# A change to a kernel

A Trainium2 kernel in Tile. Each change is traced through the code before it is run; then its result is given, and at the end why.

## The inputs

From the reference program:

~~~python
kernel_name = 'mk_adaln_d1_jaxref_r4_47b42b'
~~~

The reference program's inputs, by name, type and shape:

~~~text
L0_attn_input_: float32 [4, 512, 512]
L0_attn_in_proj_w: float32 [3136, 512]
L0_attn_conv1d_weight: float32 [2048, 1, 4]
L0_attn_conv1d_bias: float32 [2048]
L0_attn_z_bias: float32 [1024]
L0_attn_D: float32 [64]
L0_attn_out_proj_w: float32 [512, 1024]
L0_ffn_weight: float32 [512, 512]
L0_ffn_bias: float32 [512]
L0_c: float32 [4, 512]
L0_wmod: float32 [512, 3072]
~~~

## The kernel

This version passes the check below.

~~~python
from contextlib import ExitStack
from functools import partial
import numpy as np
import concourse.bass as bass
import concourse.tile as tile
from concourse import mybir
from concourse._compat import with_exitstack
from concourse.masks import make_identity
F32 = mybir.dt.float32
AF = mybir.ActivationFunctionType
ALU = mybir.AluOpType
AX = mybir.AxisListType
PSUM = bass.MemoryType.PSUM
P = 128
B, L, DM = 4, 512, 512
DI, NS, NG, NH = 1024, 64, 8, 64
HD = DI // NH
HPG = NH // NG
KS = 4
NCONV = DI + 2 * NG * NS
PROJ = NCONV + DI + NH
CH = 128
T = 256
NHALF = B * L // T
HPB = L // T
NK = DM // P
NKI = DI // P
EPS = 1e-5
SERIES = [1.0 / k for k in range(17, 1, -2)]
@with_exitstack
def adaln_mamba_block(
    ctx: ExitStack,
    tc: tile.TileContext,
    x: bass.AP,
    w_inT: bass.AP,
    conv_w: bass.AP,
    conv_b: bass.AP,
    z_b: bass.AP,
    d_skip: bass.AP,
    w_outT: bass.AP,
    ffn_w: bass.AP,
    ffn_b: bass.AP,
    cT: bass.AP,
    w_mod: bass.AP,
    out: bass.AP,
):
    nc = tc.nc
    mm = nc.tensor.matmul
    def bc(ap, n):
        return ap.unsqueeze(2).to_broadcast([ap.shape[0], ap.shape[1], n])
    def bc_mid(ap, n):
        return ap.unsqueeze(1).to_broadcast([ap.shape[0], n, ap.shape[1]])
    keep = ctx.enter_context(tc.tile_pool(name="keep", bufs=1))
    dram = ctx.enter_context(tc.tile_pool(name="dram", bufs=1, space=bass.MemoryType.DRAM))
    ps = ctx.enter_context(tc.tile_pool(name="ps", bufs=5, space=PSUM))
    wk = ctx.enter_context(tc.tile_pool(name="wk", bufs=2))
    xs_of = {}
    def load_x(h):
        tiles = []
        for j in range(2):
            xt = wk.tile([P, DM], F32, tag="xa", name=f"x_{h}_{j}", bufs=3)
            nc.sync.dma_start(xt, x[h * T + j * CH : h * T + (j + 1) * CH, :])
            tiles.append(xt)
        xs_of[h] = tiles
    load_x(0)
    ident = keep.tile([P, P], F32, name="ident")
    make_identity(nc, ident)
    ones = keep.tile([P, P], F32, name="ones")
    nc.gpsimd.memset(ones, 1.0)
    cum = keep.tile([P, 2, P], F32, name="cum")
    mid, upto = cum[:, 0, :], cum[:, 1, :]
    nc.gpsimd.affine_select(
        out=upto, in_=ones, compare_op=ALU.is_ge, fill=0.0, base=0,
        pattern=[[1, P]], channel_multiplier=-1,
    )
    after = keep.tile([P, P], F32, name="after")
    nc.gpsimd.affine_select(
        out=after, in_=ones, compare_op=ALU.is_gt, fill=0.0, base=0,
        pattern=[[-1, P]], channel_multiplier=1,
    )
    nc.vector.tensor_sub(mid, upto, upto[:, CH // 2 - 1 : CH // 2].to_broadcast([P, P]))
    mhalf = keep.tile([P, 2], F32, name="mhalf")
    nc.gpsimd.memset(mhalf, -0.5)
    NXP = 4
    xpads = []
    for i in range(NXP):
        xp = keep.tile([P, 2, 2 * HPG * 2 * HD], F32, name=f"xpad{i}")
        nc.gpsimd.memset(xp, 0.0)
        xpads.append(xp)
    NE = 4
    decays = []
    for i in range(NE):
        et = keep.tile([P, HPG, CH], F32, name=f"decay{i}")
        nc.gpsimd.memset(et[CH // 2 :, :, 0 : CH // 2], 0.0)
        decays.append(et)
    bgy = ctx.enter_context(tc.tile_pool(name="bgy", bufs=1, space=PSUM))
    gy = bgy.tile([P, 12, CH], F32, name="gy")
    cw = keep.tile([P, NCONV // P, KS], F32, name="cw")
    nc.sync.dma_start(cw, conv_w)
    cb = keep.tile([P, NCONV // P], F32, name="cb")
    nc.sync.dma_start(cb, conv_b)
    zb = keep.tile([P, NKI], F32, name="zb")
    nc.sync.dma_start(zb, z_b)
    dsk = keep.tile([P, NH], F32, name="dsk")
    nc.sync.dma_start(dsk, d_skip.partition_broadcast(P))
    nc.vector.tensor_scalar(cw, cw, 0.5, None, ALU.mult)
    nc.vector.tensor_scalar(cb, cb, 0.5, None, ALU.mult)
    nc.vector.tensor_scalar(zb, zb, 0.5, None, ALU.mult)
    win = keep.tile([P, NK, PROJ], F32, name="win")
    wout = keep.tile([P, NKI, DM], F32, name="wout")
    bwT = keep.tile([P, NK, DM], F32, name="bwT")
    modT = keep.tile([P, 4, NK, B], F32, name="modT")
    gate_d = dram.tile([B, 3, DM], F32, name="gate_d")
    sums_d = dram.tile([NHALF, 2, NH, CH], F32, name="sums_d")
    e_d = dram.tile([NHALF, NH, 2, CH], F32, name="e_d")
    r_d = dram.tile([NHALF, NH, 2, CH], F32, name="r_d")
    w_in_v = w_inT.rearrange("(k p) e -> p k e", p=P)
    def load_win(lo, hi):
        nc.sync.dma_start(win[:, :, lo:hi], w_in_v[:, :, lo:hi])
    ct = keep.tile([P, NK, B], F32, name="ct")
    nc.sync.dma_start(ct, cT)
    wm_v = w_mod.rearrange("(k p) e -> p k e", p=P)
    wms = {}
    def load_wm(t6):
        for k in range(NK):
            wms[t6, k] = wk.tile([P, DM], F32, tag="z", name=f"wm{t6}_{k}", bufs=6)
            nc.sync.dma_start(wms[t6, k], wm_v[:, k, t6 * DM : (t6 + 1) * DM])
    load_wm(1)
    load_win(NCONV + DI, PROJ)
    load_win(DI, DI + NS * NG // 2)
    load_win(DI + NS * NG, NCONV - NS * NG // 2)
    load_win(0, DI // 2)
    sc = keep.tile([P, NK, B], F32, name="sc")
    th0 = keep.tile([P, NK, B], F32, name="th0")
    nc.vector.tensor_scalar(sc, ct, 0.5, None, ALU.mult)
    nc.scalar.activation(th0, sc, AF.Tanh)
    nc.vector.scalar_tensor_tensor(sc, th0, 1.0, sc, ALU.add, ALU.mult)
    def mod_row(t6):
        pg = ps.tile([B, DM], F32, tag="mm", name=f"pg{t6}")
        for k in range(NK):
            mm(pg, sc[:, k, :], wms[t6, k], start=(k == 0), stop=(k == NK - 1))
        return pg
    def mod_cols(t6, slot):
        pg = mod_row(t6)
        row = wk.tile([B, DM], F32, tag="h2", name=f"row{t6}")
        nc.vector.tensor_scalar(row, pg, 1.0 if t6 in (1, 4) else 0.0, None, ALU.add)
        pm = ps.tile([P, NK, B], F32, tag="mm", name=f"pm{t6}")
        for dt in range(NK):
            nc.tensor.transpose(pm[:, dt, :], row[:, dt * P : (dt + 1) * P], ident[:B, :B])
        nc.vector.tensor_copy(modT[:, slot], pm)
    def gate_row(t6, res):
        pg = mod_row(t6)
        g = wk.tile([B, DM], F32, tag="t", name=f"g{t6}", bufs=1)
        sg = wk.tile([B, DM], F32, tag="h2", name=f"sg{t6}")
        ab = wk.tile([B, DM], F32, tag="h2", name=f"ab{t6}")
        nc.vector.tensor_copy(g, pg)
        nc.vector.tensor_scalar(sg, g, 0.0, 2.0, ALU.is_ge, ALU.mult)
        nc.vector.scalar_tensor_tensor(ab, g, -1.0, g, ALU.mult, ALU.max)
        nc.vector.tensor_scalar(ab, ab, 0.25, None, ALU.max)
        nc.vector.scalar_tensor_tensor(res, sg, -1.0, ab, ALU.add, ALU.mult)
    def gates_out():
        grow = wk.tile([B, 3, DM], F32, tag="gates", name="grow", bufs=1)
        brow = wk.tile([B, DM], F32, tag="th", name="brow")
        nc.sync.dma_start(brow, ffn_b.partition_broadcast(B))
        load_wm(2)
        gate_row(2, grow[:, 0, :])
        load_wm(5)
        gate_row(5, grow[:, 1, :])
        nc.vector.tensor_mul(grow[:, 2, :], grow[:, 1, :], brow)
        nc.sync.dma_start(gate_d, grow)
    def late_mod():
        load_wm(4)
        mod_cols(4, 3)
        load_wm(3)
        mod_cols(3, 2)
        nc.sync.dma_start(wout, w_outT.rearrange("(k p) e -> p k e", p=P))
    def signs(o):
        fw = wk.tile([P, DM], F32, tag="h2", name=f"fw{o}")
        nc.sync.dma_start(fw, ffn_w[o * P : (o + 1) * P, :])
        alpha = wk.tile([P, 1], F32, tag="rs1", name=f"alpha{o}")
        nc.vector.tensor_reduce(alpha, fw, AX.X, ALU.add, apply_absolute_value=True)
        nc.vector.tensor_scalar(alpha, alpha, 1.0 / DM, None, ALU.mult)
        sw = wk.tile([P, DM], F32, tag="t", name=f"sw{o}", bufs=1)
        nc.vector.tensor_scalar(sw, fw, 0.0, 2.0, ALU.is_ge, ALU.mult)
        nc.vector.tensor_scalar(sw, sw, -1.0, alpha, ALU.add, ALU.mult)
        nc.vector.tensor_sub(sw, sw, fw)
        nc.vector.tensor_add(sw, sw, fw)
        pt = ps.tile([P, NK, P], F32, tag="mm", name=f"pbw{o}")
        for i in range(NK):
            nc.tensor.transpose(pt[:, i, :], sw[:, i * P : (i + 1) * P], ident)
        nc.scalar.copy(bwT[:, :, o * P : (o + 1) * P], pt)
    mod_cols(1, 1)
    load_wm(0)
    mod_cols(0, 0)
    load_win(DI + NS * NG // 2, DI + NS * NG)
    load_win(NCONV - NS * NG // 2, NCONV)
    load_win(DI // 2, DI)
    load_win(NCONV, NCONV + DI // 2)
    load_win(NCONV + DI // 2, NCONV + DI)
    def layer_norm(tiles, name, into=None):
        n = len(tiles)
        st = wk.tile([P, n, 6], F32, tag=f"st{n}", name=f"st_{name}")
        mv = wk.tile([P, n, 2], F32, tag=f"mv{n}", name=f"mv_{name}")
        rs = wk.tile([P, n], F32, tag=f"rs{n}", name=f"rs_{name}")
        for j, t in enumerate(tiles):
            nc.vector.bn_stats(st[:, j, :], t)
            nc.vector.bn_aggr(mv[:, j, :], st[:, j, :])
        nc.vector.tensor_scalar(rs, mv[:, :, 1], EPS, None, ALU.add)
        nc.gpsimd.tensor_tensor(rs, rs, mhalf[:, :n], ALU.pow)
        for j, t in enumerate(tiles):
            nc.vector.tensor_scalar(
                into[j], t, mv[:, j, 0:1], rs[:, j : j + 1], ALU.subtract, ALU.mult
            )
    H = [dict(B={}, C={}, xt={}, xs={}, bt={}, z={}) for _ in range(NHALF)]
    def f_norm(h):
        H[h]["xn"] = xs_of.pop(h)
        layer_norm(H[h]["xn"], f"a{h}", H[h]["xn"])
    def f_hT(h):
        b = h // HPB
        hT = wk.tile([P, NK, KS - 1 + T], F32, tag="hT", name=f"hT_{h}")
        if h % HPB == 0:
            nc.gpsimd.memset(hT[:, :, 0 : KS - 1], 0.0)
        else:
            nc.gpsimd.tensor_copy(hT[:, :, 0 : KS - 1], H[h - 1]["hT"][:, :, T:])
        for d2 in range(NK // 2):
            pt = ps.tile([P, 2, T], F32, tag="mm", name=f"phT_{h}_{d2}")
            for q in range(2):
                dt = 2 * d2 + q
                for j in range(2):
                    nc.tensor.transpose(
                        pt[:, q, j * CH : (j + 1) * CH], H[h]["xn"][j][:, dt * P : (dt + 1) * P], ident
                    )
            for q in range(2):
                dt = 2 * d2 + q
                nc.scalar.activation(
                    hT[:, dt, KS - 1 :], pt[:, q, :], AF.Identity,
                    bias=modT[:, 0, dt, b : b + 1], scale=modT[:, 1, dt, b : b + 1],
                )
        H[h]["hT"] = hT
    def f_dt(h):
        hT = H[h]["hT"]
        W = 2 * NH
        def small(tag, bufs=1):
            return wk.tile([P, W], F32, tag=tag, name=f"{tag}_{h}", bufs=bufs)
        pa = ps.tile([P, W], F32, tag="mm", name=f"pa_{h}")
        for c in range(2):
            for k in range(NK):
                mm(pa[:, c * NH : (c + 1) * NH], hT[:, k, KS - 1 + c * CH : KS - 1 + (c + 1) * CH],
                   win[:, k, NCONV + DI :], start=(k == 0), stop=(k == NK - 1))
        u, r, s, q, acc, relu = (small(n) for n in ("du", "dr", "ds", "dq", "da", "dl"))
        nc.vector.tensor_scalar(relu, pa, 0.0, None, ALU.max)
        nc.scalar.activation(u, pa, AF.Abs)
        nc.scalar.activation(u, u, AF.Exp, scale=-1.0)
        nc.vector.tensor_scalar(r, u, 2.0, None, ALU.add)
        nc.vector.reciprocal(r, r)
        nc.vector.tensor_mul(s, u, r)
        nc.vector.tensor_mul(q, s, s)
        nc.vector.tensor_scalar(acc, q, SERIES[0], None, ALU.mult)
        for cf in SERIES[1:]:
            nc.vector.scalar_tensor_tensor(acc, acc, cf, q, ALU.add, ALU.mult)
        nc.vector.scalar_tensor_tensor(acc, acc, 1.0, s, ALU.add, ALU.mult)
        nc.vector.scalar_tensor_tensor(acc, acc, 2.0, relu, ALU.mult, ALU.add)
        ndt = small("ndt", 2)
        nc.vector.tensor_scalar(ndt, acc, -1.0, None, ALU.mult)
        drdt = small("drdt")
        nc.vector.reciprocal(r, acc)
        nc.vector.tensor_mul(
            drdt.rearrange("p (c h) -> p c h", c=2), r.rearrange("p (c h) -> p c h", c=2), bc_mid(dsk, 2)
        )
        H[h].update(ndt=ndt, drdt=drdt)
    def f_sums(h):
        W = 2 * NH
        ndt, drdt = H[h]["ndt"], H[h]["drdt"]
        with tc.issue_after(H[h]["last"]):
            f_sums_products(h, W, ndt, drdt)
    def f_sums_products(h, W, ndt, drdt):
        pe = ps.tile([P, 2, W], F32, tag="mm", name=f"pe_{h}")
        mm(pe[:, 0, :], after, ndt, start=True, stop=True)
        mm(pe[:, 1, :], ones, ndt, start=True, stop=True)
        ed = wk.tile([P, W], F32, tag="ed", name=f"ed_{h}")
        nc.scalar.activation(ed, pe[:, 0, :], AF.Exp)
        dec = wk.tile([P, NG, HPG], F32, tag="dec", name=f"dec_{h}")
        for r in range(2):
            part = slice(r * NS, (r + 1) * NS)
            nc.scalar.activation(
                dec[part], pe[part, 1, :].rearrange("p (j r h) -> p j r h", r=2, h=HPG)[:, :, r, :], AF.Exp
            )
        pc = ps.tile([NH, 2, 2, CH], F32, tag="mm", name=f"pc_{h}")
        for c in range(2):
            mm(pc[:, c], ndt[:, c * NH : (c + 1) * NH], cum, start=True, stop=True)
        sh = wk.tile([NH, 2, CH], F32, tag="hd", name=f"sh_{h}")
        nc.vector.tensor_copy(sh, pc[:, :, 0, :])
        nc.sync.dma_start(sums_d[h].rearrange("c h s -> h c s"), sh)
        es = wk.tile([NH, 2, CH], F32, tag="hd", name=f"es_{h}")
        nc.scalar.activation(es, pc[:, :, 1, :], AF.Exp)
        nc.sync.dma_start(e_d[h], es)
        pn = ps.tile([P, W], F32, tag="mm", name=f"pn_{h}")
        for c in range(2):
            nc.tensor.transpose(pn[:, c * NH : (c + 1) * NH], sh[:, c, :], ident[:NH, :NH])
        st = wk.tile([P, W], F32, tag="st", name=f"st_{h}")
        nc.vector.tensor_scalar(st, pn, -1.0, None, ALU.mult)
        pr = ps.tile([NH, 2, CH], F32, tag="mm", name=f"pr_{h}")
        for c in range(2):
            nc.tensor.transpose(pr[:, c, :], drdt[:, c * NH : (c + 1) * NH], ident)
        rh = wk.tile([NH, 2, CH], F32, tag="hd", name=f"rh_{h}")
        nc.vector.tensor_copy(rh, pr)
        nc.sync.dma_start(r_d[h], rh)
        H[h].update(ed=ed, dec=dec, st=st)
    def proj(pm, h, col, lo):
        for k in range(NK):
            last = mm(pm, win[:, k, col : col + P], H[h]["hT"][:, k, lo:], start=(k == 0), stop=(k == NK - 1))
        return last.ins
    def conv_pair(h, t0, name, dst=None):
        u = wk.tile([P, 2, T], F32, tag="u", name=f"u_{name}_{h}", bufs=3)
        for j in range(2):
            t = t0 + j
            pm = ps.tile([P, KS - 1 + T], F32, tag="mm", name=f"pp_{name}{j}_{h}")
            H[h]["last"] = proj(pm, h, t * P, 0)
            nc.scalar.activation(
                u[:, j, :], pm[:, KS - 1 :], AF.Identity, bias=cb[:, t : t + 1], scale=cw[:, t, KS - 1 : KS]
            )
            for k in range(KS - 1):
                nc.vector.scalar_tensor_tensor(
                    u[:, j, :], pm[:, k : k + T], cw[:, t, k : k + 1], u[:, j, :], ALU.mult, ALU.add
                )
        th = wk.tile([P, 2, T], F32, tag="th", name=f"th_{name}_{h}")
        nc.scalar.activation(th, u, AF.Tanh)
        nc.vector.scalar_tensor_tensor(u if dst is None else dst, th, 1.0, u, ALU.add, ALU.mult)
        return u
    def to_tokens(src, name):
        pt = ps.tile([P, 2, 2, P], F32, tag="mm", name=f"pt_{name}")
        for c in range(2):
            for j in range(2):
                nc.tensor.transpose(pt[:, c, j, :], src[:, j, c * CH : (c + 1) * CH], ident)
        return pt
    def f_B(h, q):
        t = wk.tile([P, 2, T], F32, tag="B", name=f"B_{h}_{q}", bufs=3)
        conv_pair(h, DI // P + 2 * q, f"B{q}", t)
        H[h]["B"][q] = t
    def f_C(h, q):
        t = wk.tile([P, 2, T], F32, tag="C", name=f"C_{h}_{q}", bufs=3)
        conv_pair(h, (DI + NG * NS) // P + 2 * q, f"C{q}", t)
        H[h]["C"][q] = t
    def f_Bt(h, q):
        pt = to_tokens(H[h]["B"][q], f"bt_{h}_{q}")
        dst = wk.tile([P, 2, 2, P], F32, tag="bt", name=f"bt_{h}_{q}", bufs=3)
        nc.scalar.copy(dst, pt)
        H[h]["bt"][q] = dst
    def f_x(h, j):
        H[h]["xc"] = conv_pair(h, 2 * j, f"x{j}")
    def f_xt(h, j):
        xc = H[h].pop("xc")
        pt = to_tokens(xc, f"xt_{h}_{j}")
        xp = xpads[(4 * h + j) % NXP]
        nc.scalar.copy(
            xp.rearrange("p c (i q e) -> p (c i) q e", q=4, e=HD)[:, :, 0:4:3, :],
            pt.rearrange("p c j (i q e) -> p (c j i) q e", q=2, e=HD),
        )
        H[h]["xt"][j] = xp
        rr = wk.tile([P, 2, T], F32, tag="rr", name=f"rr_{h}_{j}")
        for r in range(2):
            lo = (2 * j + r) * HPG
            nc.sync.dma_start(
                rr[:, r, :],
                r_d[h, lo : lo + HPG].rearrange("h c s -> h (c s)").unsqueeze(1).to_broadcast([HPG, HD, T]),
            )
        xs = wk.tile([P, 2, T], F32, tag="xs", name=f"xs_{h}_{j}", bufs=4)
        nc.gpsimd.tensor_tensor(xs, xc, rr, ALU.mult)
        H[h]["xs"][j] = xs
    def f_z(h, j):
        pm = ps.tile([P, 2, T], F32, tag="mm", name=f"pp_z{j}_{h}")
        for q in range(2):
            proj(pm[:, q, :], h, NCONV + (2 * j + q) * P, KS - 1)
        u = wk.tile([P, 2, T], F32, tag="u", name=f"uz_{h}_{j}", bufs=3)
        for q in range(2):
            nc.scalar.activation(
                u[:, q, :], pm[:, q, :], AF.Identity, bias=zb[:, 2 * j + q : 2 * j + q + 1], scale=0.5
            )
        th = wk.tile([P, 2, T], F32, tag="th", name=f"thz_{h}_{j}")
        nc.scalar.activation(th, u, AF.Tanh)
        z = wk.tile([P, 2, T], F32, tag="z", name=f"z_{h}_{j}", bufs=6)
        nc.vector.scalar_tensor_tensor(z, th, 1.0, u, ALU.add, ALU.mult)
        H[h]["z"][j] = z
    NP = NG // 2
    HPP = 2 * HPG
    states = {}
    U0, U1 = {}, {}
    n_decay = [0]
    def is_first(h, c):
        return h % HPB == 0 and c == 0
    def stage0(h, c, gp):
        n = f"{h}_{c}_{gp}"
        ets = []
        for r in range(2):
            et = decays[n_decay[0] % NE]
            n_decay[0] += 1
            lo = (2 * gp + r) * HPG
            src = sums_d[h, c, lo : lo + HPG, :]
            mid_z = CH // 2
            nc.sync.dma_start(
                et[0:mid_z].rearrange("p h s -> p (h s)"),
                src.rearrange("h s -> (h s)").partition_broadcast(mid_z),
            )
            nc.sync.dma_start(et[mid_z:, :, mid_z:], src[:, mid_z:].partition_broadcast(mid_z))
            ets.append(et)
        e = None
        if not is_first(h, c):
            e = wk.tile([P, 2, CH], F32, tag="e", name=f"e_{n}")
            for r in range(2):
                lo = (2 * gp + r) * HPG
                nc.sync.dma_start(
                    e[:, r, :],
                    e_d[h, lo : lo + HPG, c, :].unsqueeze(1).to_broadcast([HPG, HD, CH]),
                )
        U0[h, c, gp] = (ets, e)
    def glued(products):
        first = products[0]()
        with tc.issue_after(first.ins), tc.high_priority(offset=1000):
            for product in products[1:]:
                product()
    def by_rows(places, h, c, gp, stationary):
        return [
            partial(
                mm, gy[:, places[r], :], stationary[part],
                H[h]["C"][gp // 2][part, gp % 2, c * CH : (c + 1) * CH], start=True, stop=True,
            )
            for r, part in enumerate((slice(0, NS), slice(NS, P)))
        ]
    def state_out(h, c, gp):
        k = (h % HPB) * 2 + c
        return by_rows((3, 4), h, c, gp, states[h // HPB, k][:, gp, :]) if k > 0 else []
    def b_times_c(h, c, gp):
        return by_rows((8, 7), h, c, gp, H[h]["B"][gp // 2][:, gp % 2, c * CH : (c + 1) * CH])
    def stage1(h, c, gp):
        n = f"{h}_{c}_{gp}"
        ets, e = U0.pop((h, c, gp))
        gm = wk.tile([P, 2, CH], F32, tag="gm", name=f"gm_{n}", bufs=3)
        nc.vector.tensor_mul(gm, gy[:, 7:9, :], bc_mid(upto, 2))
        hd0 = c * NH + gp * HPP
        for r in range(2):
            for i in range(HPG):
                hd = hd0 + r * HPG + i
                nc.scalar.activation(
                    ets[r][:, i, :], ets[r][:, i, :], AF.Exp, bias=H[h]["st"][:, hd : hd + 1]
                )
            nc.vector.scalar_tensor_tensor(
                ets[r], ets[r], 1.0, bc_mid(gm[:, 1 - r, :], HPG), ALU.min, ALU.mult
            )
        U1[h, c, gp] = (ets, e)
    def stage2(h, c, gp):
        n = f"{h}_{c}_{gp}"
        k = (h % HPB) * 2 + c
        b = h // HPB
        ets, e = U1.pop((h, c, gp))
        hd0 = c * NH + gp * HPP
        xp = H[h]["xt"][gp][:, c, :]
        xg = xp.rearrange("p (j q e) -> p j q e", q=4, e=HD)[:, :, 0:4:3, :]
        def by_head(v):
            return v.rearrange("p (j q) -> p j q", q=2).unsqueeze(3).to_broadcast([P, HPG, 2, HD])
        py = gy[:, 0:2, :]
        for r in range(2):
            glued([
                partial(
                    mm, py[32 * j : 32 * j + 32, r, :],
                    xp[:, r * 2 * P + 32 * (2 * j + q) : r * 2 * P + 32 * (2 * j + q) + 32],
                    ets[r][:, 2 * j + q, :], start=(q == 0), stop=(q == 1),
                )
                for q in range(2) for j in range(HPG // 2)
            ])
        cs = slice(c * CH, (c + 1) * CH)
        zg = H[h]["z"][gp][:, :, cs]
        xs = H[h]["xs"][gp][:, :, cs]
        t = wk.tile([P, 2, CH], F32, tag="gm", name=f"yt_{n}", bufs=3)
        if k > 0:
            nc.vector.tensor_mul(t, gy[:, 3:5, :], e)
            nc.vector.tensor_add(t, py, t)
            nc.gpsimd.tensor_add(t, t, xs)
        else:
            nc.vector.tensor_add(t, py, xs)
        nc.gpsimd.tensor_mul(zg, t, zg)
        if k < HPB * 2 - 1:
            if gp == 0:
                states[b, k + 1] = wk.tile([P, NP, P], F32, tag="S", name=f"S_{b}_{k + 1}")
            new = states[b, k + 1][:, gp, :]
            xd = wk.tile([P, HPG, 2, HD], F32, tag="xd", name=f"xd_{n}")
            nc.gpsimd.tensor_tensor(xd, xg, by_head(H[h]["ed"][:, hd0 : hd0 + HPP]), ALU.mult)
            xd2 = xd.rearrange("p j q e -> p (j q e)")
            pst = gy[:, 9 + (c * NP + gp) % 2, :]
            bt = H[h]["bt"][gp // 2][:, c, gp % 2, :]
            for r in range(2):
                mm(pst[r * NS : (r + 1) * NS, :], bt[:, r * NS : (r + 1) * NS], xd2[:, r * P : (r + 1) * P],
                   start=True, stop=True)
            if k == 0:
                nc.vector.tensor_copy(new, pst)
            else:
                nc.gpsimd.tensor_tensor(
                    new.rearrange("p (h e) -> p h e", e=HD),
                    states[b, k][:, gp, :].rearrange("p (h e) -> p h e", e=HD),
                    bc(H[h]["dec"][:, c * NP + gp, :], HD), ALU.mult,
                )
                nc.vector.tensor_add(new, new, pst)
    gates = {}
    def load_gates(b):
        gt = wk.tile([P, 3, DM], F32, tag="gates", name=f"gates_{b}", bufs=1)
        nc.sync.dma_start(gt, gate_d[b].partition_broadcast(P))
        gates[b] = gt
    tails = {}
    def load_res(h, c):
        xr = wk.tile([P, DM], F32, tag="xa", name=f"xr_{h}_{c}", bufs=3)
        nc.sync.dma_start(xr, x[h * T + c * CH : h * T + (c + 1) * CH, :])
        tails[h, c] = xr
    def tail1(h, c):
        b = h // HPB
        x2 = tails[h, c]
        po = ps.tile([P, DM], F32, tag="mm", name=f"po_{h}_{c}")
        for g in range(NKI):
            mm(po, H[h]["z"][g // 2][:, g % 2, c * CH : (c + 1) * CH], wout[:, g, :],
               start=(g == 0), stop=(g == NKI - 1))
        t = wk.tile([P, DM], F32, tag="t", name=f"t_{h}_{c}", bufs=1)
        nc.vector.tensor_mul(t, po, gates[b][:, 0, :])
        nc.vector.tensor_add(x2, x2, t)
        layer_norm([x2], f"f{h}_{c}", [t])
        nc.gpsimd.tensor_add(x2, x2, gates[b][:, 2, :])
        tails[h, c] = (x2, t)
    def tail2(h, c):
        b = h // HPB
        x2, xn = tails[h, c]
        pt = ps.tile([P, NK, CH], F32, tag="mm", name=f"ph2_{h}_{c}")
        h2 = wk.tile([P, NK, CH], F32, tag="h2", name=f"h2_{h}_{c}")
        for dt in range(NK):
            nc.tensor.transpose(pt[:, dt, :], xn[:, dt * P : (dt + 1) * P], ident)
        for dt in range(NK):
            nc.scalar.activation(
                h2[:, dt, :], pt[:, dt, :], AF.Identity,
                bias=modT[:, 2, dt, b : b + 1], scale=modT[:, 3, dt, b : b + 1],
            )
        tails[h, c] = (x2, h2)
    def tail3(h, c):
        b = h // HPB
        x2, h2 = tails.pop((h, c))
        pf = ps.tile([P, DM], F32, tag="mm", name=f"pf_{h}_{c}")
        for k in range(NK):
            mm(pf, h2[:, k, :], bwT[:, k, :], start=(k == 0), stop=(k == NK - 1))
        o = wk.tile([P, DM], F32, tag="h2", name=f"o_{h}_{c}")
        nc.vector.tensor_mul(o, pf, gates[b][:, 1, :])
        nc.vector.tensor_add(o, o, x2)
        nc.sync.dma_start(out[h * T + c * CH : h * T + (c + 1) * CH, :], o)
    FRONT = [
        (1, load_x, ()), (2, f_norm, ()), (3, f_hT, ()), (3, f_dt, ()),
        (4, f_B, (0,)), (4, f_C, (0,)), (4, f_sums, ()), (4, f_Bt, (0,)),
        (5, f_x, (0,)), (5, f_xt, (0,)), (5, f_x, (1,)), (6, f_xt, (1,)),
        (6, f_B, (1,)), (6, f_C, (1,)), (6, f_Bt, (1,)),
        (7, f_x, (2,)), (7, f_xt, (2,)), (7, f_x, (3,)), (8, f_xt, (3,)), (8, f_z, (0,)),
    ]
    NU = 2 * NP
    steps = {}
    def at(step, f, *args):
        steps.setdefault(step, []).append((f, args))
    for h in range(NHALF):
        for step, f, args in FRONT:
            if h == 0 and f is load_x:
                continue
            at(max(-1, (h - 1) * NU + step), f, h, *args)
        for j in range(1, NP):
            at(h * NU + j - 1, f_z, h, j)
        if h % HPB == 0:
            at(h * NU + 3, load_gates, h // HPB)
        for c in range(2):
            end = h * NU + (c + 1) * NP
            at(end - 1, load_res, h, c)
            at(end, tail1, h, c)
            at(end + 1, tail2, h, c)
            at(end + 2, tail3, h, c)
    at(-1, gates_out)
    at(-1, late_mod)
    for o in range(NK):
        at(o // 2, signs, o)
    units = [(h, c, gp) for h in range(NHALF) for c in range(2) for gp in range(NP)]
    for step in range(-1, max(steps) + 1):
        for f, args in steps.get(step, []):
            f(*args)
        new = units[step + 2 : step + 3] if step >= 0 else units[0:2]
        if step < 0:
            for unit in new:
                glued(b_times_c(*unit))
                stage0(*unit)
                stage1(*unit)
        elif step < len(units):
            products = state_out(*units[step])
            for unit in new:
                products += b_times_c(*unit)
            if products:
                glued(products)
            stage2(*units[step])
            for unit in new:
                stage0(*unit)
                stage1(*unit)
_OUT = ((B, L, DM), np.float32)
def kernel(
    L0_attn_input_, L0_attn_in_proj_w, L0_attn_conv1d_weight, L0_attn_conv1d_bias, L0_attn_z_bias,
    L0_attn_D, L0_attn_out_proj_w, L0_ffn_weight, L0_ffn_bias, L0_c, L0_wmod,
):
    import concourse.bacc as bacc
    from concourse.bass_utils import run_bass_kernel_spmd
    def cols(v):
        v = np.asarray(v)
        v = v.reshape(v.shape[0] // P, P, *v.shape[1:])
        return np.ascontiguousarray(v.swapaxes(0, 1))
    ins = {
        "x": np.ascontiguousarray(np.asarray(L0_attn_input_).reshape(B * L, DM)),
        "w_inT": np.ascontiguousarray(np.asarray(L0_attn_in_proj_w).T),
        "conv_w": cols(np.asarray(L0_attn_conv1d_weight).reshape(NCONV, KS)),
        "conv_b": cols(L0_attn_conv1d_bias),
        "z_b": cols(L0_attn_z_bias),
        "d_skip": np.ascontiguousarray(L0_attn_D),
        "w_outT": np.ascontiguousarray(np.asarray(L0_attn_out_proj_w).T),
        "ffn_w": np.ascontiguousarray(L0_ffn_weight),
        "ffn_b": np.ascontiguousarray(L0_ffn_bias),
        "cT": cols(np.asarray(L0_c).T),
        "w_mod": np.ascontiguousarray(L0_wmod),
    }
    nc = bacc.Bacc("TRN2", target_bir_lowering=False, num_devices=1)
    aps = [
        nc.dram_tensor(f"in_{k}", v.shape, mybir.dt.from_np(v.dtype), kind="ExternalInput").ap()
        for k, v in ins.items()
    ]
    shape, dtype = _OUT
    res = nc.dram_tensor("res", (B * L, DM), mybir.dt.from_np(np.dtype(dtype)), kind="ExternalOutput").ap()
    with tile.TileContext(nc) as tc:
        adaln_mamba_block(tc, *aps, res)
    r = run_bass_kernel_spmd(nc, [{f"in_{k}": v for k, v in ins.items()}], core_ids=[0])
    return r.results[0]["res"].reshape(shape)
~~~

## The check

Each version is built for the chip and then run in the instruction-level simulator with its race detector on. The run must end, and the outputs must be finite and agree with the reference within bounds. A version can fail by a data race, a semaphore race, a deadlock, NaN or inf, wrong values, a read of memory that it has not written, or a refusal by the build. The simulator fills memory that was never written with NaN and refuses most reads of bytes that still belong to an earlier tile. Tile gives a tile its slot at its first write; tiles of one tag take their slots in the order in which the code first writes them, while other ready work may be reordered; a deadlock over slots is found when the kernel is built.

## Change 1, to the kernel above

~~~diff
--- before.py
+++ after.py
@@ -93,8 +93,6 @@
         et = keep.tile([P, HPG, CH], F32, name=f"decay{i}")
         nc.gpsimd.memset(et[CH // 2 :, :, 0 : CH // 2], 0.0)
         decays.append(et)
-    bgy = ctx.enter_context(tc.tile_pool(name="bgy", bufs=1, space=PSUM))
-    gy = bgy.tile([P, 12, CH], F32, name="gy")
     cw = keep.tile([P, NCONV // P, KS], F32, name="cw")
     nc.sync.dma_start(cw, conv_w)
     cb = keep.tile([P, NCONV // P], F32, name="cb")
@@ -270,10 +268,7 @@
         H[h].update(ndt=ndt, drdt=drdt)
     def f_sums(h):
         W = 2 * NH
-        ndt, drdt = H[h]["ndt"], H[h]["drdt"]
-        with tc.issue_after(H[h]["last"]):
-            f_sums_products(h, W, ndt, drdt)
-    def f_sums_products(h, W, ndt, drdt):
+        ndt = H[h]["ndt"]
         pe = ps.tile([P, 2, W], F32, tag="mm", name=f"pe_{h}")
         mm(pe[:, 0, :], after, ndt, start=True, stop=True)
         mm(pe[:, 1, :], ones, ndt, start=True, stop=True)
@@ -294,6 +289,10 @@
         es = wk.tile([NH, 2, CH], F32, tag="hd", name=f"es_{h}")
         nc.scalar.activation(es, pc[:, :, 1, :], AF.Exp)
         nc.sync.dma_start(e_d[h], es)
+        H[h].update(ed=ed, dec=dec, sh=sh)
+    def f_turned_sums(h):
+        W = 2 * NH
+        sh, drdt = H[h]["sh"], H[h]["drdt"]
         pn = ps.tile([P, W], F32, tag="mm", name=f"pn_{h}")
         for c in range(2):
             nc.tensor.transpose(pn[:, c * NH : (c + 1) * NH], sh[:, c, :], ident[:NH, :NH])
@@ -305,7 +304,7 @@
         rh = wk.tile([NH, 2, CH], F32, tag="hd", name=f"rh_{h}")
         nc.vector.tensor_copy(rh, pr)
         nc.sync.dma_start(r_d[h], rh)
-        H[h].update(ed=ed, dec=dec, st=st)
+        H[h].update(st=st)
     def proj(pm, h, col, lo):
         for k in range(NK):
             last = mm(pm, win[:, k, col : col + P], H[h]["hT"][:, k, lo:], start=(k == 0), stop=(k == NK - 1))
@@ -347,9 +346,9 @@
         nc.scalar.copy(dst, pt)
         H[h]["bt"][q] = dst
     def f_x(h, j):
-        H[h]["xc"] = conv_pair(h, 2 * j, f"x{j}")
+        H[h]["xc", j] = conv_pair(h, 2 * j, f"x{j}")
     def f_xt(h, j):
-        xc = H[h].pop("xc")
+        xc = H[h].pop(("xc", j))
         pt = to_tokens(xc, f"xt_{h}_{j}")
         xp = xpads[(4 * h + j) % NXP]
         nc.scalar.copy(
@@ -370,7 +369,7 @@
     def f_z(h, j):
         pm = ps.tile([P, 2, T], F32, tag="mm", name=f"pp_z{j}_{h}")
         for q in range(2):
-            proj(pm[:, q, :], h, NCONV + (2 * j + q) * P, KS - 1)
+            H[h]["last"] = proj(pm[:, q, :], h, NCONV + (2 * j + q) * P, KS - 1)
         u = wk.tile([P, 2, T], F32, tag="u", name=f"uz_{h}_{j}", bufs=3)
         for q in range(2):
             nc.scalar.activation(
@@ -384,7 +383,7 @@
     NP = NG // 2
     HPP = 2 * HPG
     states = {}
-    U0, U1 = {}, {}
+    U0, U1, G = {}, {}, {}
     n_decay = [0]
     def is_first(h, c):
         return h % HPB == 0 and c == 0
@@ -418,24 +417,33 @@
         with tc.issue_after(first.ins), tc.high_priority(offset=1000):
             for product in products[1:]:
                 product()
-    def by_rows(places, h, c, gp, stationary):
+    def by_rows(gy, slot, h, c, gp, stationary):
         return [
             partial(
-                mm, gy[:, places[r], :], stationary[part],
+                mm, gy[:, r, slot, :], stationary[part],
                 H[h]["C"][gp // 2][part, gp % 2, c * CH : (c + 1) * CH], start=True, stop=True,
             )
             for r, part in enumerate((slice(0, NS), slice(NS, P)))
         ]
-    def state_out(h, c, gp):
-        k = (h % HPB) * 2 + c
-        return by_rows((3, 4), h, c, gp, states[h // HPB, k][:, gp, :]) if k > 0 else []
-    def b_times_c(h, c, gp):
-        return by_rows((8, 7), h, c, gp, H[h]["B"][gp // 2][:, gp % 2, c * CH : (c + 1) * CH])
+    def burst(old, new):
+        gy = ps.tile([P, 2, 4, CH], F32, tag="gy", bufs=1, name="gy_" + "_".join(map(str, old or new)))
+        products = []
+        if old is not None:
+            h, c, gp = old
+            k = (h % HPB) * 2 + c
+            if k > 0:
+                products += by_rows(gy, 1, h, c, gp, states[h // HPB, k][:, gp, :])
+                G[old, 1] = gy
+        if new is not None:
+            h, c, gp = new
+            products += by_rows(gy, 0, h, c, gp, H[h]["B"][gp // 2][:, gp % 2, c * CH : (c + 1) * CH])
+            G[new, 0] = gy
+        glued(products)
     def stage1(h, c, gp):
         n = f"{h}_{c}_{gp}"
         ets, e = U0.pop((h, c, gp))
         gm = wk.tile([P, 2, CH], F32, tag="gm", name=f"gm_{n}", bufs=3)
-        nc.vector.tensor_mul(gm, gy[:, 7:9, :], bc_mid(upto, 2))
+        nc.vector.tensor_mul(gm, G.pop(((h, c, gp), 0))[:, :, 0, :], bc_mid(upto, 2))
         hd0 = c * NH + gp * HPP
         for r in range(2):
             for i in range(HPG):
@@ -444,7 +452,7 @@
                     ets[r][:, i, :], ets[r][:, i, :], AF.Exp, bias=H[h]["st"][:, hd : hd + 1]
                 )
             nc.vector.scalar_tensor_tensor(
-                ets[r], ets[r], 1.0, bc_mid(gm[:, 1 - r, :], HPG), ALU.min, ALU.mult
+                ets[r], ets[r], 1.0, bc_mid(gm[:, r, :], HPG), ALU.min, ALU.mult
             )
         U1[h, c, gp] = (ets, e)
     def stage2(h, c, gp):
@@ -457,7 +465,7 @@
         xg = xp.rearrange("p (j q e) -> p j q e", q=4, e=HD)[:, :, 0:4:3, :]
         def by_head(v):
             return v.rearrange("p (j q) -> p j q", q=2).unsqueeze(3).to_broadcast([P, HPG, 2, HD])
-        py = gy[:, 0:2, :]
+        py = ps.tile([P, 2, CH], F32, tag="y", bufs=1, name=f"py_{n}")
         for r in range(2):
             glued([
                 partial(
@@ -472,7 +480,7 @@
         xs = H[h]["xs"][gp][:, :, cs]
         t = wk.tile([P, 2, CH], F32, tag="gm", name=f"yt_{n}", bufs=3)
         if k > 0:
-            nc.vector.tensor_mul(t, gy[:, 3:5, :], e)
+            nc.vector.tensor_mul(t, G.pop(((h, c, gp), 1))[:, :, 1, :], e)
             nc.vector.tensor_add(t, py, t)
             nc.gpsimd.tensor_add(t, t, xs)
         else:
@@ -485,7 +493,7 @@
             xd = wk.tile([P, HPG, 2, HD], F32, tag="xd", name=f"xd_{n}")
             nc.gpsimd.tensor_tensor(xd, xg, by_head(H[h]["ed"][:, hd0 : hd0 + HPP]), ALU.mult)
             xd2 = xd.rearrange("p j q e -> p (j q e)")
-            pst = gy[:, 9 + (c * NP + gp) % 2, :]
+            pst = ps.tile([P, P], F32, tag="mm", name=f"pst_{n}")
             bt = H[h]["bt"][gp // 2][:, c, gp % 2, :]
             for r in range(2):
                 mm(pst[r * NS : (r + 1) * NS, :], bt[:, r * NS : (r + 1) * NS], xd2[:, r * P : (r + 1) * P],
@@ -545,12 +553,16 @@
         nc.vector.tensor_mul(o, pf, gates[b][:, 1, :])
         nc.vector.tensor_add(o, o, x2)
         nc.sync.dma_start(out[h * T + c * CH : h * T + (c + 1) * CH, :], o)
+    def behind(h, f, *args):
+        with tc.issue_after(H[h]["last"]):
+            f(h, *args)
     FRONT = [
         (1, load_x, ()), (2, f_norm, ()), (3, f_hT, ()), (3, f_dt, ()),
-        (4, f_B, (0,)), (4, f_C, (0,)), (4, f_sums, ()), (4, f_Bt, (0,)),
-        (5, f_x, (0,)), (5, f_xt, (0,)), (5, f_x, (1,)), (6, f_xt, (1,)),
-        (6, f_B, (1,)), (6, f_C, (1,)), (6, f_Bt, (1,)),
-        (7, f_x, (2,)), (7, f_xt, (2,)), (7, f_x, (3,)), (8, f_xt, (3,)), (8, f_z, (0,)),
+        (4, f_B, (0,)), (4, f_C, (0,)), (5, f_x, (0,)), (5, behind, (f_sums,)), (5, behind, (f_Bt, 0)),
+        (5, f_x, (1,)), (5, behind, (f_xt, 0)), (5, behind, (f_turned_sums,)),
+        (6, f_B, (1,)), (6, f_C, (1,)), (6, behind, (f_xt, 1)),
+        (7, f_x, (2,)), (7, behind, (f_Bt, 1)), (7, f_x, (3,)), (7, behind, (f_xt, 2)),
+        (8, f_z, (0,)), (8, behind, (f_xt, 3)),
     ]
     NU = 2 * NP
     steps = {}
@@ -582,15 +594,12 @@
         new = units[step + 2 : step + 3] if step >= 0 else units[0:2]
         if step < 0:
             for unit in new:
-                glued(b_times_c(*unit))
+                burst(None, unit)
                 stage0(*unit)
                 stage1(*unit)
         elif step < len(units):
-            products = state_out(*units[step])
-            for unit in new:
-                products += b_times_c(*unit)
-            if products:
-                glued(products)
+            if new or not is_first(*units[step][:2]):
+                burst(units[step], new[0] if new else None)
             stage2(*units[step])
             for unit in new:
                 stage0(*unit)
~~~

### Trace

1. The diff, hunk by hunk.
 - Removes pool `bgy` and the shared PSUM tile `gy` [P,12,CH] (3 banks).
 - Splits `f_sums`: the first part keeps `pe`, `ed`, `dec`, `pc`, `sh`, `es` and writes `sums_d[h]` and `e_d[h]`. The new `f_turned_sums` makes `pn`, `st`, `pr`, `rh` and writes `r_d[h]`.
 - `xc` is keyed by `("xc", j)`, and `f_z` sets `H[h]["last"]`.
 - `by_rows` takes a `gy` tile and a slot. `burst` allocates `gy` [P,2,4,CH], tag "gy", bufs=1, with dictionary `G` carrying it to its readers.
 - `stage1` reads slot 0 with gm index `r`; `stage2` reads slot 1; `py` gets tag "y"; `pst` moves to tag "mm".
 - `behind` is new and FRONT is reordered; the unit loop calls `burst`.

2. PSUM space. "mm" takes 5 banks of 2 KiB. `gy` holds 2·4·128·4 = 4096 B, so 2 banks. `py` holds 1024 B, padded to one bank. The total is 8 of 8, which fits.

3. Bank use inside `gy`. Index `r` steps 4·128·4 = 2048 B, so r=0 lies in bank 0 and r=1 in bank 1. The two products of `by_rows` use partitions 0–63 and 64–127 of their operands, which are different row tiles. The Trainium skill's PSUM page forbids different row tiles writing one bank at the same time; `gy[:, r, slot, :]` keeps them in separate banks. Slots 0 and 1 of one r use the same row tile. That is sound.

4. Is the group index still right? Formerly places (8,7) put r=0 at 8, and `gm[:, 1 - r]` picked index 1 of 7:9, which is r=0. Now r=0 is at index 0 and `gm[:, r, :]` reads it. The two agree. State products at (3,4) were read in r order, as `[:, :, 1, :]` does now.

5. Is any `gy` missing for its reader? At step -1, `burst(None, unit)` runs for units 0 and 1, each followed by its `stage1`, which pops `(unit, 0)`. At step 0 the old unit is (0,0,0), so k=0 and there is no slot 1; the new unit is units[2]. `stage2` skips slot 1 because `if k > 0` fails. At step 4, old (0,1,0) has k=1, `G[old, 1]` is set, and `stage2` pops it. At step 31 `new` is empty and the old unit is (7,1,3), with k=3, so only state products are issued. With bufs=1, the earlier burst's readers `stage1`/`stage2` are coded before the next burst, so the slot comes free.

6. `pst` is [P,P] f32 in one "mm" slot. Its two matmuls share row group K=128 and differ in output partitions 0–63 and 64–127. Its reader on VectorE follows in the same `stage2`, which releases it.

7. Tag "u" with bufs=3: `f_x(0)` and `f_x(1)` are live together before `f_xt(0)`. Next, `f_B(1)` and `f_C(1)` take the third and the freed slot while x1 waits for `f_xt(1)`. B and C release theirs in their own `conv_pair`. Later x2, x3 and the z tile make three, with x2 released by `f_xt(2)`, coded before `f_z`. No cycle appears.

8. Tag "hd" with bufs=2: `sh`, `es`, then `rh`. `rh` needs the slot of `sh` or of `es`: the last readers of `sh` are the `pn` transposes and the `sums_d` DMA, that of `es` is the `e_d` DMA, all coded before `rh`. That closes.

9. The moved DRAM traffic. Who writes `r_d[h]` before `f_xt` reads it? The read is `r_d[h, lo : lo + HPG].rearrange(...)` in `f_xt`, into `rr`. The only write is `nc.sync.dma_start(r_d[h], rh)`, now in `f_turned_sums`. FRONT has, in order: `(5, f_x, (1,)), (5, behind, (f_xt, 0)), (5, behind, (f_turned_sums,))`.

10. First trip, h=0: `max(-1, (0-1)*8 + 5)` = -1, and `steps[-1]` keeps list order. `f_xt(0,0)` is called first and issues two loads of `r_d[0, 0:8]` and `r_d[0, 8:16]`; only afterwards does `f_turned_sums(0)` issue the write. In the former order, `(4, f_sums, ())` came before `(5, f_xt, (0,))`.

11. Can Tile's dependency tracking put this right? It orders by program order: the later write is a write after read of those bytes and waits for the loads. No earlier writer exists, so the loads wait for none. `behind` adds only an edge to the last projection on TensorE, and the reading DMAs sit on `nc.sync`.

12. Could another half have filled those bytes? `r_d` is [NHALF, NH, 2, CH] in a bufs=1 DRAM pool, and each half has its own `[h]`. For h=1, steps 0+5 of both functions land at step 5 in the same order, so `r_d[1, 0:16]` is unwritten too. Every half fails for j=0, while j=1..3 come after the write. The rows read would be unwritten fill.

13. The other split values: `st` is read in `stage1`, after the whole step's functions, so `H[h]["st"]` is set. `sums_d` and `e_d` are written in `f_sums`, before `stage0`. `ed` and `dec` are likewise in time. `drdt` comes from `f_dt`. These close.

14. Weighing: PSUM, the `G` hand-over and slots hold. The fault certain on every schedule is the read of `r_d[h]` by `f_xt(h, 0)` before its only write. How Tile handles a tile whose first access is a read is not shown, so a build stop is possible; otherwise NaN fill is read. The forecast is a read of memory never written.

Verdict before the run: it reads memory that it has not written, or goes out of bounds (chance of passing: 3 in 100).

### Result

The version produced NaN or inf.

~~~text
NonfiniteError: r_d_118 has 32768 nan elements, 100%
~~~

## Trying a fix

Steps 9 and 10 found it. `r_d_118` is likely `r_d`; 32768 is one broadcast load of `f_xt(0, 0)`, 8·16·256 elements, and 100% says none was written. The repair must write `r_d[h]` first; swapping two FRONT entries keeps the split. Later `f_xt` calls already follow it.

~~~diff
--- before.py
+++ after.py
@@ -560,5 +560,5 @@
         (1, load_x, ()), (2, f_norm, ()), (3, f_hT, ()), (3, f_dt, ()),
         (4, f_B, (0,)), (4, f_C, (0,)), (5, f_x, (0,)), (5, behind, (f_sums,)), (5, behind, (f_Bt, 0)),
-        (5, f_x, (1,)), (5, behind, (f_xt, 0)), (5, behind, (f_turned_sums,)),
+        (5, f_x, (1,)), (5, behind, (f_turned_sums,)), (5, behind, (f_xt, 0)),
         (6, f_B, (1,)), (6, f_C, (1,)), (6, behind, (f_xt, 1)),
         (7, f_x, (2,)), (7, behind, (f_Bt, 1)), (7, f_x, (3,)), (7, behind, (f_xt, 2)),
~~~

The write of `r_d[h]` now precedes the loads in program order, so both loads of `f_xt(h, 0)` wait for it. Both calls stay behind the last product of `f_x(h, 1)`. `pn` and `pr` are evacuated before `pt` needs a slot, and `rh` takes a slot of tag "hd" without needing `f_xt`. No space total changes. The remaining risk is a slot fault of the new order or a PSUM fault that the NaN hid, but the lifetimes recounted close. Chance of passing: 88 in 100.

The patched version passed the check.

The run confirms that the order of the two FRONT entries was the fault and that no second fault hid behind it in the simulator; the patched version was not run on a chip. The patch cures the fault and gives up only the listed place of `f_xt(h, 0)`. "`pn` and `pr` are evacuated before `pt` needs a slot" goes too far: tag "mm" has 5 slots, so `pt` may take another one.

## Why change 1 failed

The deciding rule is that Tile takes dependencies from program order, so a DRAM scratch tile has to be written in the code before its first load. It comes from the code and Tile's tracking. Before the change, `(4, f_sums, ())` stood ahead of `(5, f_xt, (0,))`. A chip would be harmed too: the j=0 loads would fetch whatever HBM held, and these values go through `xs` into the output.

The trace in hindsight. The forecast named the right fault, though the check reported it as NaN rather than as a read of unwritten memory. Steps 9 to 11 decided it.

Step 5 is false in "At step 31 `new` is empty and the old unit is (7,1,3)". There are 8·2·4 = 64 units; step 31 has old unit (3,1,3) and new unit `units[33]`. Unit (7,1,3) is step 63, and `new` is empty at steps 62 and 63. The hand-over through `G` still holds, and the patched version passed with it.

The result settles step 14's doubt about a build stop: the version was built and the NaN fill was read.

To carry over. When a function that writes a DRAM scratch tile is split and its parts are rescheduled, walk the schedule list for the first trip and check that the entry holding the write comes before the first entry that loads those bytes; an added issue-order edge on another engine does not supply that order.
